# A change to a kernel

A Trainium2 kernel in raw Bass. Each change is traced through the code before it is run; then its result is given, and at the end why.

## The inputs

The reference program's inputs, by name, type and shape:

~~~text
L0_attn_hidden_states: float32 [8, 256, 128]
L0_attn_conv_w: float32 [128, 4]
L0_attn_Wq: float32 [128, 64]
L0_attn_Wk: float32 [128, 64]
L0_attn_Wv: float32 [128, 128]
L0_attn_Wb: float32 [128, 4]
L0_attn_Wg: float32 [128, 128]
L0_attn_norm_w: float32 [32]
L0_attn_Wo: float32 [128, 128]
L0_ffn_Wq: float32 [16, 64, 128]
L0_ffn_Wk: float32 [16, 64, 128]
L0_ffn_Wv: float32 [8, 64, 128]
L0_ffn_Ws: float32 [16, 8, 128]
L0_ffn_Wd: float32 [16, 8, 128]
L0_ffn_Wo: float32 [8, 128, 64]
~~~

## The kernel

This version passes the check below. Parts that the changes do not touch are left out, as marked.

~~~python
import concourse.bass as bass
from concourse import mybir
from contextlib import ExitStack
F32 = mybir.dt.float32
F32R = mybir.dt.float32r
ALU = mybir.AluOpType
ACT = mybir.ActivationFunctionType
X = mybir.AxisListType.X
B, L, C = 8, 256, 128
P = 128
NT = L // P
H, DH, E = 16, 64, 8
NQ, NL = 4, 32
DV1 = DH + 1
NPAIR = H * DH // P
HD, DK, DV, CH = 4, 16, 32, 64
DP = 32
LEVELS = 6
NEG_BIG = -3.0e38
CONSTS, POOL_STEPS, DVE_FFN, DVE_DELTA, MASKS = 14, 5, 21, 54, 5
EPS = 1e-5
SETUP_JOBS = [("Wg", 1), ("Wv", 0), ("Wqk0", 4), ("Wqk2", 5), ("Wqk1", 4), ("Wqk3", 5), ("Wo0", 4), ("Wo1", 5)]
BETWEEN = {0: ["v", "weights", "keep"], 1: ["xT", "aT"], 2: ["low", "gate", "pv0"], 3: [("qk", 0), "omix2"],
           4: [("qk", 2), "omix3"], 5: [("shift", 1), ("qk", 4)], 6: [("shift", 3), ("qk", 6)], 7: [("shift", 5), ("qk", 7), "vmix0"], 8: [("shift", 7)]}
AFTER = {2: [("top", 0), "omix0", "pv1", "omix1", ("top", 1), "sigmoids"], 3: [("top", 2), ("qk", 1)],
         4: [("shift", 0), ("top", 3), "mix", "res", ("qk", 3)],
         5: [("shift", 2), "pvT", ("qk", 5)], 6: [("shift", 4)],
         7: [("shift", 6), "vmix1", "stats"], 8: ["vmix2", "mT", "vmix3", "normalize"]}
STAGE_OF = {"weights": "output", "aT": "output", "res": "output", "keep": "attend", "v": "attend", "stats": "norm", "normalize": "norm"}
STAGE_OF.update({f"omix{j}": "output" for j in range(4)})
FFN_ORDER = []
for k in range(9):
    if k < 8:
        FFN_ORDER.append(("attend", ("scores", k)))
    FFN_ORDER += [(STAGE_OF.get(what, "front"), what) for what in BETWEEN.get(k, ())]
    if k:
        FFN_ORDER.append(("attend", ("values", k - 1)))
    FFN_ORDER += [(STAGE_OF.get(what, "front"), what) for what in AFTER.get(k, ())]
FFN_BANKS, side = {}, 0
for stage, what in FFN_ORDER:
    name, c = what if isinstance(what, tuple) else (what, None)
    if what == "mT":
        FFN_BANKS[what] = [("mT", 2)]
    elif what in ("xT", "gate", "pv0", "pv1", "res") or name == "qk" or name[1:4] == "mix":
        FFN_BANKS[what] = [(f"qk{c}" if name == "qk" else what, side)]
        side = 1 - side
# ... lines 47 to 52 left out
def ffn_jobs(stages):
    return [job for stage, what in FFN_ORDER if stage in stages for job in FFN_BANKS.get(what, ())]
INVERSE = [(w, k, t) for k in range(1, LEVELS)
           for w, t in ([("T", 0), ("T", 1), ("U", 0), ("V", 0), ("U", 1), ("V", 1)] if k < LEVELS - 1 else
                        [("T", 0), ("T", 1), ("V", 0), ("V", 1)])]
SCAN_AT = {0: ["S1"], 2: ["ws1"], 3: ["S2"], 4: ["ws2"], 6: ["S3"], 7: ["ws3"], 8: ["out"],
           9: ["square"], 13: ["gate"], 14: ["turn"], 16: ["residual"]}
FRONT_AT = {0: ["normalize"], 2: ["xT"], 3: ["conv3"], 4: ["conv2"], 5: ["conv1", "conv0"],
# ... lines 61 to 63 left out
DELTA_ORDER = [("scan", "start"), ("front", "stats")]
# ... lines 65 to 67 left out
DELTA_BANKS = {"S1": [("S1", 4)], "ws1": [("ws1", 5)], "S2": [("S2", 4)], "ws2": [("ws2", 5)], "S3": [("S3", 4)],
# ... lines 69 to 74 left out
def delta_jobs(stages, tag):
    return [(name + tag, b) for stage, step in DELTA_ORDER if stage in stages for name, b in DELTA_BANKS.get(step, ())]
def parts(order, marks):
    steps, taken, out = [what for _, what in order], set(), []
    for mark, extra in marks:
        part = set(steps[:steps.index(mark) + 1]) - taken
        taken |= part
        out.append((part, set(extra)))
    return out + [(set(steps) - taken, set())]
FIRST_INPUTS = {"xT", "low", "gate", "pv0", "pv1", ("top", 0), ("top", 1)}
CONVOLUTION = {"stats", "normalize", "xT", "conv3", "conv2", "conv1", "conv0", "silu"}
LAST_ATTENTION = parts(FFN_ORDER, [(("scores", 3), ["stats"]), (("scores", 4), ["normalize"]), (("values", 3), ["xT"]),
                                   (("scores", 5), ["conv3"]), (("values", 4), ["conv2"]), (("scores", 6), ["conv1", "conv0"]),
                                   (("scores", 7), ["silu"])])
LAST_MIX = parts(FFN_ORDER, [("omix0", ["proj", "norms"]), ("omix1", ["sigmoids0"]), ("omix2", ["sigmoids1"]), ("omix3", ["keys", "tq"])])
CONVOLVED = {what for _, what in DELTA_ORDER} - CONVOLUTION - set().union(*(extra for _, extra in LAST_MIX))
LAST_INVERSE = parts(DELTA_ORDER, [(INVERSE[0], ["stats"]), (INVERSE[1], ["normalize"]), (INVERSE[3], ["xT"]), (INVERSE[4], ["low", "gate"]),
                                   (INVERSE[7], ["pv0"]), (INVERSE[8], [("top", 0)]), (INVERSE[10], ["pv1", ("top", 1)]),
                                   (INVERSE[13], ["sigmoids"]), (INVERSE[14], [("top", 2)]), (INVERSE[16], [("top", 3)]),
                                   (INVERSE[19], ["mix"]), (INVERSE[21], ["pvT"])])
EARLY = set().union(*(extra for _, extra in LAST_INVERSE)) - {"stats", "normalize"}
EARLY_BANKS = [("xT", 6), ("gate", 7), ("pv0", 6), ("pv1", 7)]
LAST_SCAN = parts(DELTA_ORDER, [("S1", [("qk", 0)]), ("S2", [("qk", 1), ("shift", 0)]), ("S3", [("qk", 2), ("shift", 1)]),
                               ("ws3", [("qk", 3)]), ("out", [("shift", 2)]), ("square", [("shift", 3)]), ("gate", [("qk", 4)])])
FRONT_REST = {what for _, what in FFN_ORDER} - EARLY - set().union(*(extra for _, extra in LAST_SCAN))
class Chain:
    def __init__(self, eng, sem):
        self.eng, self.sem, self.base, self.i, self.per, self.n = eng, sem, 0, 0, 0, 0
    def loop(self, i, per):
        self.base, self.i, self.per, self.n = self.base + self.n, i, per, 0
    def end(self, times):
        assert self.n == self.per, self.n
        self.base, self.i, self.per, self.n = self.base + times * self.per, 0, 0, 0
    def link(self, ins):
        self.n += 1
        ins.then_inc(self.sem, 1)
        self.eng.wait_ge(self.sem, self.i * self.per + (self.base + self.n))
class Jobs:
    def __init__(self, jobs, base, times):
        self.base, self.per, self.at = dict(base), {b: 0 for b in range(8)}, {}
        for name, bank in jobs:
            self.at[name] = (bank, self.per[bank])
            self.per[bank] += 1
        self.end = {b: base[b] + times * self.per[b] for b in range(8)}
    def bank(self, name):
        return self.at[name][0]
    def before(self, name, i):
        bank, k = self.at[name]
        return i * self.per[bank] + (self.base[bank] + k)
    def done(self, name, i):
        bank, k = self.at[name]
        return i * self.per[bank] + (self.base[bank] + k + 1)
def build(nc, hid, conv_w, dWq, dWk, dWv, dWb, dWg, norm_w, dWo, fWq, fWk, fWv, fWs, fWd, fWo, out):
    with ExitStack() as ctx:
        def sb(name, shape, dt=F32):
            return ctx.enter_context(nc.sbuf_tensor(name, shape, dt))
        def sem(name):
            return ctx.enter_context(nc.semaphore(name))
        ident = sb("ident", [P, P])
        own16 = sb("own16", [P, 8])
        neg_half16 = sb("neg_half16", [P, NT * 2 * HD])
        tie = sb("tie", [P, E])
        self_f = sb("self_f", [P, H, P])
        sel = sb("sel", [P, H, P], F32R)
# ... lines 139 to 141 left out
        WgT = sb("WgT", [P, 2 * P])
        WoT = sb("WoT", [DH, E, P])
        x = sb("x", [P, B * NT, C])
        bdv = sb("bdv", [P, NL, 8, H])
        staged = bdv[:, :, :, :].rearrange("p l m h -> p (l m h)")
        wst = staged[:, 0:22 * C].rearrange("p (n c) -> p n c", c=C)
        wost = staged[:, 22 * C:22 * C + E * DH].rearrange("p (e d) -> p e d", d=DH)
        stat = sb("stat", [P, NT, 6])
        mv = sb("mv", [P, NT, 4])
# ... lines 151 to 166 left out
        sig = sb("sig", [P, NT, H, E])
        mix = sb("mix", [P, H, NT, E, 2])
        mixT = sb("mixT", [P, H, NL])
        pv = sb("pv", [P, NT, E, 2, DH])
        pvT = sb("pvT", [P, NL, DH])
        vm = sb("vm", [P, NL, DH])
        v = sb("v", [P, NT * H, DV1])
        negm = sb("negm", [P, NT, H])
        nmT = sb("nmT", [P, L], F32R)
        PT = sb("PT", [P, 4, NT, L])
        attn = sb("attn", [P, NT, H, DV1])
        rden = sb("rden", [P, NT * H])
        maskw = sb("maskw", [P, E, NT * H])
        maskT = sb("maskT", [P, E, NL])
        bdo = sb("bdo", [P, NL, 8, E])
        aT = sb("aT", [P, NL, DH])
        yT = sb("yT", [DH, NT, E, NQ, NL])
        convw = sb("convw", [P, 4])
        normw = sb("normw", [P, DV])
        dW = sb("dW", [P, 2 * HD * DK + 2 * HD * DV + HD])
        dWo_sb = sb("dWo_sb", [P, C])
        with nc.sbuf_tensor("qkh", [P, NPAIR, 2, L], F32R) as qkh, nc.sbuf_tensor("qkl", [P, NPAIR, 2, L], F32R) as qkl:
# ... lines 189 to 191 left out
        def over(tensor, at, *shape):
            n = 1
            for m in shape:
                n *= m
            names = "abcd"[:len(shape)]
            return tensor[:, at:at + n].rearrange(f"p ({' '.join(names)}) -> p {' '.join(names)}", **dict(zip(names, shape)))
# ... lines 198 to 210 left out
        TT = over(f_bdo, 0, NT, HD, P)
        WT = over(f_bdo, 1024, L)
        Uv = over(f_bdo, 1280, NT, P)
        U = over(f_bdo, 1536, NT, P)
        St = over(f_PT, 1536, 4, P)
        NPR = 2 * HD * DK + 2 * HD * DV + HD
# ... lines 217 to 224 left out
        hT = over(f_vm, 772, L)
        sqs = over(f_vm, 1028, NT, 2 * HD * DK)
        sg = over(f_vm, 1284, NT, HD * DV + HD)
        ss = over(f_vm, 1804, NT, 2 * HD)
        rn = over(f_vm, 1820, NT, 2 * HD)
        ms = over(f_vm, 1836, NT, HD)
        rr = over(f_vm, 1844, NT, HD)
        msc = over(f_vm, 1852, NT, HD)
        m3 = over(f_self, 0, 2, P)
        m0 = over(f_self, 384, P)
        mlev = over(f_self, 640, LEVELS - 1, P)
        mhead = over(f_self, 1280, P)
        bank = [ctx.enter_context(nc.psum_tensor(f"bank{b}", [P, 512], F32)) for b in range(8)]
        full = [sem(f"full{b}") for b in range(8)]
        free = [sem(f"free{b}") for b in range(8)]
        first_in = sem("first_in")
        hid_in = sem("hid_in")
        Wg_in = sem("Wg_in")
        Wv_in = sem("Wv_in")
        Wqk_in = sem("Wqk_in")
        Wo_in = sem("Wo_in")
        const_done = sem("const_done")
        wT_hi = sem("wT_hi")
        dve_step = sem("dve_step")
        pool_step = sem("pool_step")
        var_ready = sem("var_ready")
        rstd_ready = sem("rstd_ready")
        xn_ready = sem("xn_ready")
        xlo_ready = sem("xlo_ready")
        egate_ready = sem("egate_ready")
        mixT_ready = sem("mixT_ready")
        bdv_ready = sem("bdv_ready")
        pvT_ready = sem("pvT_ready")
        qkhi_ready = sem("qkhi_ready")
        v_ready = sem("v_ready")
        maskT_ready = sem("maskT_ready")
        bdo_ready = sem("bdo_ready")
        aT_ready = sem("aT_ready")
        masks_done = sem("masks_done")
        dw_in = sem("dw_in")
        sel_ready = sem("sel_ready")
        conv_ready = sem("conv_ready")
        hexp_ready = sem("hexp_ready")
# ... lines 268 to 277 left out
        stored = sem("stored")
        base = {b: 0 for b in range(8)}
        setup = Jobs(SETUP_JOBS, base, 1)
        def ffn_phase(base, early=()):
            phase = [Jobs([job for job in ffn_jobs(("front",)) if job[0] not in early], base, 1)]
            for stages, times in ((("attend", "front"), 1), (("attend", "front", "output"), B - 2), (("attend", "output"), 1), (("output",), 1)):
                phase.append(Jobs(ffn_jobs(stages), phase[-1].end, times))
            return phase
# ... lines 286 to 292 left out
        ffn.append(ffn_phase(delta[-1].end, [name for name, _ in EARLY_BANKS]))
        def layer(eng, ffn_turns, delta_turn, chain=None, setup_first=None, setup_rest=None, before_delta=None, before_first=None):
            def ffn_until_last(phase, turn):
                jobs = ffn[phase]
                turn(jobs[1], 0, 2, 1, 0, None)
                with eng.Fori(0, B - 3) as i:
                    if chain:
                        chain.loop(i, DVE_FFN)
                    turn(jobs[2], i, i + 3, i + 2, i + 1, i)
                if chain:
                    chain.end(B - 3)
                turn(jobs[2], B - 3, None, B - 1, B - 2, B - 3)
            turn = ffn_turns[0]
            turn(ffn[0][0], 0, 0, None, None, None)
            if setup_first:
                setup_first()
            turn(ffn[0][0], 0, None, 0, None, None, FIRST_INPUTS)
            if setup_rest:
                setup_rest()
            turn(ffn[0][0], 0, 1, 0, None, None, {what for _, what in FFN_ORDER} - FIRST_INPUTS)
            ffn_until_last(0, turn)
            if before_delta:
                before_delta()
            for ffn_part, front_part in LAST_ATTENTION:
                turn(ffn[0][3], 0, None, None, B - 1, B - 2, ffn_part)
                delta_turn(delta[0], 0, "", None, None, 0, 1, front_part)
            if before_first:
                before_first()
            for ffn_part, front_part in LAST_MIX:
                turn(ffn[0][4], 0, None, None, None, B - 1, ffn_part)
                delta_turn(delta[0], 0, "", None, None, 0, 1, front_part)
            delta_turn(delta[0], 0, "", None, None, 0, 1, CONVOLVED)
            delta_turn(delta[1], 0, "", 0, None, 1, 0)
            with eng.Fori(0, B // 2 - 1) as i:
                if chain:
                    chain.loop(i, DVE_DELTA)
                delta_turn(delta[2], i, "a", 2 * i + 1, 2 * i, 2 * i + 2, 1)
                delta_turn(delta[2], i, "b", 2 * i + 2, 2 * i + 1, 2 * i + 3, 0)
            if chain:
                chain.end(B // 2 - 1)
            turn = ffn_turns[1]
            for inverse_part, front_part in LAST_INVERSE:
                delta_turn(delta[3], 0, "", B - 1, B - 2, None, 1, inverse_part)
                turn(delta[3], 0, 0, 0, None, None, front_part)
            for scan_part, front_part in LAST_SCAN:
                delta_turn(delta[4], 0, "", None, B - 1, None, 0, scan_part)
                turn(ffn[1][0], 0, None, 0, None, None, front_part)
            turn(ffn[1][0], 0, 1, 0, None, None, FRONT_REST)
            ffn_until_last(1, turn)
            turn(ffn[1][3], 0, None, None, B - 1, B - 2)
            turn(ffn[1][4], 0, None, None, None, B - 1)
        CREDIT = {b: 0 if b < 2 else 1 for b in range(8)}
        def turn(eng, jobs, name, i):
            b = jobs.bank(name)
            n = jobs.before(name, i) + CREDIT[b]
            if isinstance(n, int) and n == 0:
                return
            eng.wait_ge(free[b], n)
        def filled(eng, jobs, name, i):
            eng.wait_ge(full[jobs.bank(name)], jobs.done(name, i))
        def moved(eng, jobs, name, i):
            b = jobs.bank(name)
            eng.wait_ge(free[b], jobs.done(name, i) + CREDIT[b])
        def all_moved(eng, jobs, names, i, but=None):
            last = {}
            for name in sorted(names, key=lambda name: jobs.at[name][1]):
                last[jobs.bank(name)] = name
            for b, name in last.items():
                if b != but:
                    moved(eng, jobs, name, i)
        def heads(h, part):
            return slice(DH * (h % 2), DH * (h % 2) + DH)
        block = ctx.enter_context(nc.Block())
        @block.sync
        def _(sp):
            sp.dma_start(x[:, 0:NT, :], hid[0:1].rearrange("b (n p) c -> p (b n) c", p=P)).then_inc(first_in, 16)
            sp.dma_start(wst[:, 0:8, :], fWq.rearrange("h d c -> (h d) c").rearrange("(n p) c -> p n c", p=P)).then_inc(Wqk_in, 16)
            sp.dma_start(wst[:, 8:16, :], fWk.rearrange("h d c -> (h d) c").rearrange("(n p) c -> p n c", p=P)).then_inc(Wqk_in, 16)
            sp.dma_start(wost[:, :, :], fWo.rearrange("e f d -> f e d")).then_inc(Wo_in, 16)
            sp.dma_start(x[:, NT:B * NT, :], hid[1:B].rearrange("b (n p) c -> p (b n) c", p=P)).then_inc(hid_in, 16)
            sp.dma_start(convw[:, :], conv_w).then_inc(dw_in, 16)
            sp.dma_start(normw[:, :], norm_w.unsqueeze(0).to_broadcast([P, DV])).then_inc(dw_in, 16)
            at = 0
            for w in (dWq, dWk, dWv, dWg, dWb):
                sp.dma_start(dW[:, at:at + w.shape[1]], w).then_inc(dw_in, 16)
                at += w.shape[1]
            sp.dma_start(dWo_sb[:, :], dWo).then_inc(dw_in, 16)
            cut = (B - 1) * NT
            moved(sp, ffn[1][3], "res", 0)
            sp.dma_start(out[0:B - 1].rearrange("b (n p) c -> p (b n) c", p=P), x[:, 0:cut, :]).then_inc(stored, 16)
            moved(sp, ffn[1][4], "res", 0)
            sp.dma_start(out[B - 1:B].rearrange("b (n p) c -> p (b n) c", p=P), x[:, cut:cut + NT, :]).then_inc(stored, 16)
            sp.wait_ge(stored, 2 * 16)
        @block.gpsimd
        def _(pool):
            step = Chain(pool, pool_step)
            pool.memset(neg_half16[:, :], -0.5).then_inc(const_done, 1)
            for e in range(E):
                pool.memset(tie[:, e:e + 1], float(E - e)).then_inc(const_done, 1)
            step.link(pool.memset(ident[:, :], 0.0))
            pool.affine_select(out=ident[:, :], in_=ident[:, :], compare_op=ALU.not_equal, fill=1.0,
                               base=0, pattern=[[-1, P]], channel_multiplier=1).then_inc(const_done, 1)
            step.link(pool.memset(own16[:, :], 1.0))
            step.link(pool.affine_select(out=own16[:, :], in_=own16[:, :], compare_op=ALU.is_ge, fill=0.0,
                                         base=0, pattern=[[-16, 8]], channel_multiplier=1))
            step.link(pool.affine_select(out=own16[:, :], in_=own16[:, :], compare_op=ALU.is_ge, fill=0.0,
                                         base=15, pattern=[[16, 8]], channel_multiplier=-1))
            step.link(pool.memset(self_f[:, :, :], 0.0))
            step.link(pool.affine_select(out=self_f[:, :, :], in_=self_f[:, :, :], compare_op=ALU.not_equal,
                                         fill=1.0, base=0, pattern=[[-1, H], [0, P]], channel_multiplier=1))
            pool.memset(mix[:, :, :, :, :], 0.0).then_inc(const_done, 1)
            pool.memset(pv[:, :, :, :, :], 0.0).then_inc(const_done, 1)
            pool.memset(v[:, :, DH:DV1], 1.0).then_inc(const_done, 1)
            pool.memset(nmT[:, :].bitcast(F32), 0.0).then_inc(const_done, 1)
            def masks():
                pool.wait_ge(sel_ready, 1)
                def keep(ap, base, pattern, channel, last=False):
                    ins = pool.affine_select(out=ap, in_=ap, compare_op=ALU.is_ge, fill=0.0, base=base, pattern=pattern,
                                             channel_multiplier=channel)
                    if last:
                        ins.then_inc(masks_done, 1)
                    else:
                        step.link(ins)
                step.link(pool.memset(m3[:, :, :], 1.0))
                step.link(pool.memset(m3[0:CH, :, CH:P], 0.0))
                keep(m3[:, 0, :], -1, [[1, P]], -1, True)
                keep(m3[:, 1, :], 0, [[1, P]], -1, True)
                step.link(pool.memset(mhead, 1.0))
                keep(mhead, 0, [[-DP, HD], [0, DV]], 1)
                keep(mhead, DP - 1, [[DP, HD], [0, DV]], -1, True)
                for k in range(1, LEVELS):
                    s, mask_k = 1 << k, mlev[:, k - 1, :]
                    halves = mask_k.rearrange("p (n two s) -> p n two s", two=2, s=s)
                    step.link(pool.memset(mask_k, 1.0))
                    step.link(pool.memset(halves[:, :, 1, :], 0.0))
                    keep(halves[:, :, 0, :], -s, [[-2 * s, P // (2 * s)], [0, s]], 1)
                    keep(halves[:, :, 0, :], 2 * s - 1, [[2 * s, P // (2 * s)], [0, s]], -1)
                step.link(pool.memset(m0, 0.0))
                odd = m0.rearrange("p (n two) -> p n two", two=2)[:, :, 1]
                step.link(pool.affine_select(out=odd, in_=odd, compare_op=ALU.not_equal, fill=1.0, base=0,
                                             pattern=[[-2, P // 2]], channel_multiplier=1))
                pool.wait_ge(const_done, CONSTS)
                pool.tensor_tensor(m0, ident[:, :], m0, ALU.subtract).then_inc(masks_done, 1)
                pool.tensor_tensor(mlev, ident[:, :].unsqueeze(1).to_broadcast([P, LEVELS - 1, P]), mlev, ALU.subtract).then_inc(masks_done, 1)
            def delta_turn(jobs, i, tag, inverse, scan, front, s, part=None):
                AA, XX = AA_of[1 - s], XX_of[1 - s]
                for stage, what in DELTA_ORDER:
                    if part is not None and what not in part:
                        continue
                    if stage == "front" and front is not None:
                        if what == "stats":
                            pool.wait_ge(var_ready, front + (B + 1))
                            pool.tensor_tensor(rstd[:, :], vare[:, :], neg_half16[:, 0:NT], ALU.pow).then_inc(rstd_ready, 1)
                        elif what == "norms":
                            pool.wait_ge(ss_ready, front + 1)
                            pool.tensor_tensor(rn[:, :, :], ss[:, :, :], neg_half16[:, :].rearrange("p (n g) -> p n g", n=NT),
                                               ALU.pow).then_inc(rn_ready, 1)
                    if stage == "scan" and scan is not None and what == "square":
                        pool.wait_ge(ms_ready, scan + 1)
                        pool.tensor_tensor(rr[:, :, :], ms[:, :, :], neg_half16[:, 0:NT * HD].rearrange("p (n g) -> p n g", n=NT),
                                           ALU.pow).then_inc(rr_ready, 1)
            def ffn_turn(phase):
                def turn_of(jobs, i, norm, front, attend, output, part=None):
                    for stage, what in FFN_ORDER:
                        if part is not None and what not in part:
                            continue
                        if norm is not None and what == "stats":
                            pool.wait_ge(var_ready, norm + (2 * phase * B + 1))
                            pool.tensor_tensor(rstd[:, :], vare[:, :], neg_half16[:, 0:NT], ALU.pow).then_inc(rstd_ready, 1)
                        elif stage == "front" and front is not None:
                            if what == "mix":
                                pool.wait_ge(mixT_ready, front + (phase * B + 1))
                                for j in range(0, NL, 8):
                                    pool.tensor_tensor(bdv[:, j:j + 8, :, :],
                                                       mixT[:, :, j:j + 8].rearrange("p h l -> p l h").unsqueeze(2).to_broadcast([P, 8, 8, H]),
                                                       own16[:, :].unsqueeze(1).unsqueeze(3).to_broadcast([P, 8, 8, H]),
                                                       ALU.mult).then_inc(bdv_ready, 1)
                        elif output is not None and what == "weights":
                            pool.wait_ge(maskT_ready, output + (phase * B + 1))
                            for j in range(0, NL, 8):
                                pool.tensor_tensor(bdo[:, j:j + 8, :, :],
                                                   maskT[:, :, j:j + 8].rearrange("p e l -> p l e").unsqueeze(2).to_broadcast([P, 8, 8, E]),
                                                   own16[:, :].unsqueeze(1).unsqueeze(3).to_broadcast([P, 8, 8, E]),
                                                   ALU.mult).then_inc(bdo_ready, 1)
                return turn_of
            layer(pool, (ffn_turn(0), ffn_turn(1)), delta_turn, setup_rest=masks)
        @block.vector
        def _(dve):
            step = Chain(dve, dve_step)
            for b in range(2, 8):
                dve.sem_inc(free[b], 1)
            def setup_first():
                dve.wait_ge(const_done, CONSTS)
            def setup_rest():
                dve.wait_ge(pool_step, POOL_STEPS)
                dve.tensor_copy(sel[:, :, :], self_f[:, :, :]).then_inc(sel_ready, 1)
                for n, j in enumerate((0, 2, 1, 3)):
                    b = setup.bank(f"Wqk{j}")
                    dve.wait_ge(wT_hi, n + 1)
                    dve.tensor_tensor(WTl[:, 4 * j:4 * j + 4, :], bank[b][:, :].rearrange("p (n c) -> p n c", c=P),
                                      WTh[:, 4 * j:4 * j + 4, :].bitcast(F32), ALU.subtract).then_inc(free[b], 1)
                dve.wait_ge(hid_in, 16)
            def layer_stats(i):
                for t in range(NT):
                    last = dve.bn_stats(stat[:, t, :], x[:, bass.ds(i * NT + t, 1), :].rearrange("p a c -> p (a c)"))
                step.link(last)
                dve.tensor_tensor(mv[:, :, 0], stat[:, :, 1], stat[:, :, 4], ALU.add)
                dve.tensor_tensor(mv[:, :, 1], stat[:, :, 1], stat[:, :, 4], ALU.subtract)
                step.link(dve.tensor_tensor(mv[:, :, 2], stat[:, :, 2], stat[:, :, 5], ALU.add))
                dve.tensor_scalar(mean[:, :], mv[:, :, 0], 0.5, None, ALU.mult)
                dve.scalar_tensor_tensor(mv[:, :, 3], mv[:, :, 1], 0.25, mv[:, :, 1], ALU.mult, ALU.mult)
                step.link(dve.tensor_scalar(mv[:, :, 2], mv[:, :, 2], 1.0 / C, EPS, ALU.mult, ALU.add))
                dve.tensor_tensor(vare[:, :], mv[:, :, 2], mv[:, :, 3], ALU.add).then_inc(var_ready, 1)
            def normalize(i, ln):
                dve.wait_ge(rstd_ready, ln + 1)
                for t in range(NT):
                    dve.tensor_scalar(xn[:, t, :], x[:, bass.ds(i * NT + t, 1), :].rearrange("p a c -> p (a c)"),
                                      mean[:, t:t + 1], rstd[:, t:t + 1], ALU.subtract, ALU.mult).then_inc(xn_ready, 1)
            def delta_turn(jobs, i, tag, inverse, scan, front, s, part=None):
                qk_w, v_w = 2 * HD * DK, HD * DV
                def heads_over(ap, width):
                    return ap.unsqueeze(3).to_broadcast([P, NT, HD, width])
                def by_head(ap, width):
                    return ap.rearrange("p n (h d) -> p n h d", d=width)
# ... lines 517 to 619 left out
                if inverse is not None and (part is None or "Uv" in part):
                    moved(dve, jobs, f"Uv{tag}", i)
            def ffn_turn(phase):
                def turn_of(jobs, i, norm, front, attend, output, part=None):
                    n = None if front is None else front + phase * B
                    def groups(ap):
                        return ap.unsqueeze(2).to_broadcast([P, 64, E])
                    ties = tie[:, :].unsqueeze(1).to_broadcast([P, 64, E])
                    def top_two(part):
                        if part == 0:
# ... lines 630 to 646 left out
                    def value_sigmoids():
                        dve.wait_ge(egate_ready, n + 1)
                        step.link(dve.tensor_scalar(sig[:, :, :, :], egate[:, :, :, :], 1.0, None, ALU.add))
                        step.link(dve.reciprocal(sig[:, :, :, :], sig[:, :, :, :]))
                    def value_mix():
                        step.link(dve.tensor_tensor(mix[:, :, :, :, 0].rearrange("p h n e -> p n h e"), mask[:, :, 0, :, :],
                                                    sig[:, :, :, :], ALU.mult))
                        dve.transpose(mixT[:, :, :], mix[:, :, :, :, :].rearrange("p h n e x -> p h (n e x)")).then_inc(mixT_ready, 1)
                    def values_turned():
                        all_moved(dve, jobs, ("pv0", "pv1"), i)
                        dve.transpose(pvT[:, :, :].rearrange("p l d -> p d l"),
                                      pv[:, :, :, :, :].rearrange("p n e x d -> p d (n e x)")).then_inc(pvT_ready, 1)
                    def low_part(c):
                        b = jobs.bank(f"qk{c}")
                        dve.wait_ge(qkhi_ready, NPAIR * n + (c + 1))
                        dve.tensor_tensor(qkl[:, c, :, :], bank[b][:, :].rearrange("p (a t) -> p a t", a=2),
                                          qkh[:, c, :, :].bitcast(F32), ALU.subtract).then_inc(free[b], 1)
                    def head_max(h):
                        b = jobs.bank(f"S{h}")
                        filled(dve, jobs, f"S{h}", i)
                        dve.tensor_reduce(negm[:, :, h], bank[b][:, :].rearrange("p (n j) -> p n j", n=NT),
                                          X, ALU.max, negate=True).then_inc(free[b], 1)
# ... lines 669 to 686 left out
                    def output_step(what):
# ... lines 688 to 693 left out
                        elif what == "aT":
                            dve.transpose(aT[:, :, :].rearrange("p l d -> p d l"),
                                          attn[:, :, :, 0:DH].rearrange("p n h d -> p d (n h)")).then_inc(aT_ready, 1)
                        elif what == "res":
                            xi = x[:, bass.ds(output * NT, NT), :]
# ... lines 699 to 701 left out
                    for stage, what in FFN_ORDER:
# ... lines 703 to 714 left out
                        elif attend is not None and what == "v":
                            dve.transpose(v[:, :, 0:DH].rearrange("p g d -> p d g"),
                                          vm[:, :, :].rearrange("p l d -> p d l")).then_inc(v_ready, 1)
                    if front is not None and (part is None or "vmix3" in part):
# ... lines 719 to 723 left out
            def past_zeros():
                dve.wait_ge(masks_done, MASKS)
                dve.wait_ge(dw_in, 8 * 16)
            def more_zeros():
                for qkp in qkp_of:
                    step.link(dve.memset(qkp[:, :, :, :, DK:DP], 0.0))
                step.link(dve.memset(St[:, 0, :], 0.0))
            dve.wait_ge(first_in, 16)
            layer(dve, (ffn_turn(0), ffn_turn(1)), delta_turn, step, setup_first, setup_rest, past_zeros, more_zeros)
        @block.scalar
        def _(act):
            act.dma_start(wst[:, 20, :], fWs.rearrange("h e c -> (h e) c")).then_inc(Wg_in, 16)
            act.dma_start(wst[:, 21, :], fWd.rearrange("h e c -> (h e) c")).then_inc(Wg_in, 16)
            act.dma_start(wst[:, 16:20, :], fWv.rearrange("h d c -> (h d) c").rearrange("(n p) c -> p n c", p=P)).then_inc(Wv_in, 16)
            def setup_first():
                filled(act, setup, "Wg", 0)
                act.activation(WgT[:, :], bank[1][:, 0:2 * P], ACT.Copy).then_inc(free[1], 1)
                filled(act, setup, "Wv", 0)
                act.activation(WvT[:, :], bank[0][:, :], ACT.Copy).then_inc(free[0], 1)
            def setup_rest():
                for j in (0, 2, 1, 3):
                    filled(act, setup, f"Wqk{j}", 0)
                    act.activation(WTh[:, 4 * j:4 * j + 4, :], bank[setup.bank(f"Wqk{j}")][:, :].rearrange("p (n c) -> p n c", c=P),
                                   ACT.Copy).then_inc(wT_hi, 1)
                for j in range(2):
                    b = setup.bank(f"Wo{j}")
                    filled(act, setup, f"Wo{j}", 0)
                    act.activation(WoT[:, 4 * j:4 * j + 4, :], bank[b][0:DH, :].rearrange("p (n c) -> p n c", c=P),
                                   ACT.Copy).then_inc(free[b], 1)
            def ffn_turn(phase):
                def turn_of(jobs, i, norm, front, attend, output, part=None):
                    def read(name):
                        filled(act, jobs, name, i)
                        return bank[jobs.bank(name)]
                    def freeing(name):
                        return free[jobs.bank(name)]
                    def probabilities(h):
                        o = read(f"ST{h}")
                        if h >= 4:
                            filled(act, jobs, f"at{h // 2 - 2}", i)
                        act.activation(PT[:, h % 4, :, :], o[:, :].rearrange("p (n t) -> p n t", n=NT),
                                       ACT.Exp, scale=DH ** -0.5).then_inc(freeing(f"ST{h}"), 1)
                    def attn_out(g):
                        act.activation(attn[:, :, 2 * g:2 * g + 2, :].rearrange("p n h d -> p h n d"),
                                       read(f"at{g}")[:, 0:4 * DV1].rearrange("p (h n d) -> p h n d", h=2, n=NT),
                                       ACT.Copy).then_inc(freeing(f"at{g}"), 1)
                    def high_part(c):
                        act.activation(qkh[:, c, :, :], read(f"qk{c}")[:, :].rearrange("p (a t) -> p a t", a=2),
                                       ACT.Copy).then_inc(qkhi_ready, 1)
                    def expert_values(t):
                        act.activation(pv[:, t, :, 0, :], read(f"pv{t}")[:, :].rearrange("p (e d) -> p e d", d=DH),
                                       ACT.Copy).then_inc(freeing(f"pv{t}"), 1)
                    def front_step(what):
                        name, c = what if isinstance(what, tuple) else (what, None)
# ... lines 778 to 790 left out
                        elif name[0:4] == "vmix":
                            j = int(name[4])
                            act.activation(vm[:, 8 * j:8 * j + 8, :], read(name)[:, :].rearrange("p (l d) -> p l d", d=DH),
                                           ACT.Copy).then_inc(freeing(name), 1)
                        elif what == "mT":
                            act.activation(nmT[0:H, :], read("mT")[0:H, 0:L], ACT.Copy).then_inc(freeing("mT"), 1)
                    for stage, what in FFN_ORDER:
                        if part is not None and what not in part:
# ... lines 799 to 810 left out
                        elif output is not None and name[0:4] == "omix":
                            j = int(name[4])
                            act.activation(yT[:, :, :, :, 8 * j:8 * j + 8].rearrange("p n e q l -> p q (n e) l"),
                                           read(name)[0:DH, :].rearrange("p (l q c) -> p q c l", q=NQ, c=NT * E),
                                           ACT.Copy).then_inc(freeing(name), 1)
                return turn_of
            def delta_turn(jobs, i, tag, inverse, scan, front, s, part=None):
                XX, qkT = XX_of[s], qkT_of[1 - s]
                def out_of(job):
                    filled(act, jobs, job + tag, i)
                    return bank[jobs.bank(job + tag)]
                def freeing(job):
                    return free[jobs.bank(job + tag)]
                for stage, what in DELTA_ORDER:
                    if part is not None and what not in part:
                        continue
                    if stage == "inverse" and inverse is not None:
                        if what[0] in ("U", "V") and what != "Uv":
                            (w, k, t), job = what, f"{what[0]}{what[1]}{what[2]}"
                            act.activation(XX[:, HD * t:HD * t + HD, 0 if w == "U" else 1, :],
                                           out_of(job)[:, :].rearrange("p (h t) -> p h t", h=HD), ACT.Copy).then_inc(freeing(job), 1)
                        elif what == "WT":
                            act.activation(WT[:, :], out_of("WT")[:, 0:L], ACT.Copy).then_inc(freeing("WT"), 1)
                        elif what == "Uv":
                            act.activation(Uv[:, :, :].rearrange("p n m -> p (n m)"), out_of("Uv")[:, 0:L], ACT.Copy).then_inc(freeing("Uv"), 1)
                    elif stage == "scan" and scan is not None:
                        if what == "out":
                            for t in range(NT):
                                act.activation(o_sb[:, t, :], out_of(f"o{t}")[:, 0:P], ACT.Copy).then_inc(freeing(f"o{t}"), 1)
                        elif what == "turn":
                            act.activation(yT_d[:, :], out_of("yT")[:, 0:L], ACT.Copy).then_inc(freeing("yT"), 1)
                    elif stage == "front" and front is not None:
                        if what == "xT":
                            act.activation(xpad[:, 3:3 + L], out_of("xT")[:, 0:L], ACT.Copy).then_inc(freeing("xT"), 1)
                        elif what == "conv0":
                            act.wait_ge(conv_ready, front + 1)
                            act.activation(hexp[:, :], hacc[:, :], ACT.Exp, scale=-1.0).then_inc(hexp_ready, 1)
                        elif what == "proj":
                            for t in range(NT):
                                act.activation(pr[:, t, :], out_of(f"proj{t}")[:, 0:NPR], ACT.Copy).then_inc(freeing(f"proj{t}"), 1)
                            moved(act, jobs, f"proj0{tag}", i)
                            moved(act, jobs, f"proj1{tag}", i)
                            act.activation(sg[:, :, :], pr[:, :, NPR - HD * DV - HD:NPR], ACT.Exp, scale=-1.0).then_inc(gexp_ready, 1)
                        elif what == "tq":
                            for t in range(NT):
                                act.activation(qkT[:, t, :, :].rearrange("p w t -> p (w t)"), out_of(f"tq{t}")[:, 0:3 * P],
                                               ACT.Copy).then_inc(freeing(f"tq{t}"), 1)
            layer(act, (ffn_turn(0), ffn_turn(1)), delta_turn, None, setup_first, setup_rest)
        @block.tensor
        def _(pe):
            pe.wait_ge(const_done, CONSTS)
            def weights_turned(job, source, at, n, rows=P):
                turn(pe, setup, job, 0)
                b = setup.bank(job)
                for k in range(n):
                    last = pe.transpose(bank[b][0:rows, P * k:P * k + P], source[:, at + k, :], ident[:, :])
                last.then_inc(full[b], 1)
            def setup_first():
                pe.wait_ge(Wg_in, 2 * 16)
                weights_turned("Wg", wst, 20, 2)
                pe.wait_ge(Wv_in, 16)
                weights_turned("Wv", wst, 16, 4)
            def setup_rest():
                pe.wait_ge(Wqk_in, 2 * 16)
                for j in (0, 2, 1, 3):
                    weights_turned(f"Wqk{j}", wst, 4 * j, 4)
                pe.wait_ge(Wo_in, 16)
                for j in range(2):
                    weights_turned(f"Wo{j}", wost, 4 * j, 4, DH)
                moved(pe, setup, "Wqk1", 0)
                moved(pe, setup, "Wqk3", 0)
            def ffn_turn(phase):
                def turn_of(jobs, i, norm, front, attend, output, part=None):
                    def out_of(name):
                        turn(pe, jobs, name, i)
                        return bank[jobs.bank(name)]
                    def done(last, name):
                        last.then_inc(full[jobs.bank(name)], 1)
                    def inputs_turned():
                        o = out_of("xT")
                        pe.wait_ge(xn_ready, 2 * front + (4 * phase * B + 2))
                        for t in range(NT):
                            last = pe.transpose(o[:, P * t:P * t + P], xn[:, t, :], ident[:, :])
                        done(last, "xT")
                    def gates():
                        moved(pe, jobs, "xT", i)
                        o = out_of("gate")
                        for t in range(NT):
                            last = pe.matmul(o[:, 2 * P * t:2 * P * t + 2 * P], xT[:, P * t:P * t + P], WgT[:, :], start=True, stop=True)
                        done(last, "gate")
                    def expert_values(t):
                        o = out_of(f"pv{t}")
                        done(pe.matmul(o[:, :], xT[:, P * t:P * t + P], WvT[:, :], start=True, stop=True), f"pv{t}")
                    def project(c):
                        o = out_of(f"qk{c}")
                        for a in range(2):
                            w, oa = NPAIR * a + c, o[:, L * a:L * a + L]
                            pe.matmul(oa, WTh[:, w, :], xTh[:, :], start=True, stop=False)
                            pe.matmul(oa, WTh[:, w, :], xTl[:, :], start=False, stop=False)
                            last = pe.matmul(oa, WTl[:, w, :], xTh[:, :], start=False, stop=True)
                        done(last, f"qk{c}")
                    def shift_scores(h):
                        o, r, c = out_of(f"S{h}"), heads(h, 0), h // 2
                        for t in range(NT):
                            last = pe.matmul(o[:, L * t:L * t + L], qkh[r, c, 0, P * t:P * t + P], qkh[r, c, 1, :], start=True, stop=True)
                        done(last, f"S{h}")
                    def scores(h):
                        o, r, c = out_of(f"ST{h}"), heads(h, 0), h // 2
                        for t in range(NT):
                            ot, tj = o[:, L * t:L * t + L], slice(P * t, P * t + P)
                            pe.matmul(ot, qkh[r, c, 1, tj], qkh[r, c, 0, :], start=True, stop=False)
                            pe.matmul(ot, qkh[r, c, 1, tj], qkl[r, c, 0, :], start=False, stop=False)
                            pe.matmul(ot, qkl[r, c, 1, tj], qkh[r, c, 0, :], start=False, stop=False)
                            last = pe.matmul(ot, sel[:, h, :], nmT[:, :], start=False, stop=True)
                        done(last, f"ST{h}")
                    def attended(h):
                        g = h // 2
                        o = out_of(f"at{g}") if h % 2 == 0 else bank[jobs.bank(f"at{g}")]
                        moved(pe, jobs, f"ST{h}", i)
                        for t in range(NT):
                            ot = o[:, (2 * (h % 2) + t) * DV1:(2 * (h % 2) + t + 1) * DV1]
                            for tj in range(NT):
                                last = pe.matmul(ot, PT[:, h % 4, tj, P * t:P * t + P], v[:, H * tj + h, :],
                                                 start=(tj == 0), stop=(tj == NT - 1))
                        if h % 2:
                            done(last, f"at{g}")
                    def front_step(what):
# ... lines 938 to 952 left out
                        elif name[0:4] == "vmix":
# ... lines 954 to 958 left out
                            for k in range(8):
                                last = pe.matmul(o[:, DH * k:DH * k + DH], bdv[:, 8 * j + k, :, :].rearrange("p m h -> p (m h)"),
                                                 pvT[:, 8 * j + k, :], start=True, stop=True)
                            done(last, name)
# ... lines 963 to 968 left out
                    def output_step(what):
                        if what[0:4] == "omix":
# ... lines 971 to 975 left out
                            for k in range(8):
                                last = pe.matmul(o[0:DH, DH * k:DH * k + DH], aT[:, 8 * j + k, :],
                                                 bdo[:, 8 * j + k, :, :].rearrange("p m e -> p (m e)"), start=True, stop=True)
                            done(last, what)
# ... lines 980 to 1006 left out
                return turn_of
            def delta_turn(jobs, i, tag, inverse, scan, front, s, part=None):
                def out_of(job):
                    turn(pe, jobs, job + tag, i)
                    return bank[jobs.bank(job + tag)]
                def done(last, job):
                    last.then_inc(full[jobs.bank(job + tag)], 1)
                def wait_moved(job):
                    moved(pe, jobs, job + tag, i)
# ... lines 1016 to 1125 left out
_INS = ["L0_attn_hidden_states", "L0_attn_conv_w", "L0_attn_Wq", "L0_attn_Wk", "L0_attn_Wv", "L0_attn_Wb", "L0_attn_Wg",
        "L0_attn_norm_w", "L0_attn_Wo", "L0_ffn_Wq", "L0_ffn_Wk", "L0_ffn_Wv", "L0_ffn_Ws", "L0_ffn_Wd", "L0_ffn_Wo"]
def kernel(**inputs):
# ... lines 1129 to 1133 left out
    for name in _INS:
        a = np.ascontiguousarray(inputs[name])
        arrays[name] = a
        args.append(nc.dram_tensor(name, a.shape, mybir.dt.from_np(a.dtype), kind="ExternalInput").ap())
    args.append(nc.dram_tensor("out", (B, L, C), F32, kind="ExternalOutput").ap())
# ... lines 1139 to 1142 left out
~~~

## The check

Each version is built for the chip and then run in the instruction-level simulator with its race detector on. The run must end, and the outputs must be finite and agree with the reference within bounds. A version can fail by a data race, a semaphore race, a deadlock, NaN or inf, wrong values, a read of memory that it has not written, or a refusal by the build. The simulator fills memory that was never written with NaN and refuses most reads of bytes that still belong to an earlier tile. The race detector takes semaphore waits and drains, with what follows from them, as order. Queue order serves between TensorE's matmuls and transposes, except in the row-tile case below; on another engine it does not order a compute instruction's write after an earlier compute instruction's read, whatever the distance. It also counts as data races, when nothing orders them, two engines on one PSUM bank and 32-partition quadrant, reads included; two matmuls from different row tiles of one tiling mode into one bank and quadrant; and two Pool instructions in which different Q7 cores both read or both write the same 16 partitions, the cores being counted from each operand's start partition. A wait on an engine's compute instruction covers its earlier compute instructions. Most reads of SBUF or PSUM bytes last written under another tensor's name are refused, padding included.

## Change 1, to the kernel above

~~~diff
--- before.py
+++ after.py
@@ -17,7 +17,7 @@
 DP = 32
 LEVELS = 6
 NEG_BIG = -3.0e38
-CONSTS, POOL_STEPS, DVE_FFN, DVE_DELTA, MASKS = 14, 5, 21, 54, 5
+CONSTS, POOL_STEPS, DVE_FFN, DVE_DELTA, MASKS = 13, 6, 21, 54, 5
 EPS = 1e-5
 SETUP_JOBS = [("Wg", 1), ("Wv", 0), ("Wqk0", 4), ("Wqk2", 5), ("Wqk1", 4), ("Wqk3", 5), ("Wo0", 4), ("Wo1", 5)]
 BETWEEN = {0: ["v", "weights", "keep"], 1: ["xT", "aT"], 2: ["low", "gate", "pv0"], 3: [("qk", 0), "omix2"],
@@ -243,6 +243,7 @@
         Wv_in = sem("Wv_in")
         Wqk_in = sem("Wqk_in")
         Wo_in = sem("Wo_in")
+        ident_ready = sem("ident_ready")
         const_done = sem("const_done")
         wT_hi = sem("wT_hi")
         dve_step = sem("dve_step")
@@ -387,25 +388,27 @@
         def _(pool):
             step = Chain(pool, pool_step)
             pool.memset(neg_half16[:, :], -0.5).then_inc(const_done, 1)
-            for e in range(E):
-                pool.memset(tie[:, e:e + 1], float(E - e)).then_inc(const_done, 1)
             step.link(pool.memset(ident[:, :], 0.0))
             pool.affine_select(out=ident[:, :], in_=ident[:, :], compare_op=ALU.not_equal, fill=1.0,
-                               base=0, pattern=[[-1, P]], channel_multiplier=1).then_inc(const_done, 1)
-            step.link(pool.memset(own16[:, :], 1.0))
-            step.link(pool.affine_select(out=own16[:, :], in_=own16[:, :], compare_op=ALU.is_ge, fill=0.0,
-                                         base=0, pattern=[[-16, 8]], channel_multiplier=1))
-            step.link(pool.affine_select(out=own16[:, :], in_=own16[:, :], compare_op=ALU.is_ge, fill=0.0,
-                                         base=15, pattern=[[16, 8]], channel_multiplier=-1))
-            step.link(pool.memset(self_f[:, :, :], 0.0))
-            step.link(pool.affine_select(out=self_f[:, :, :], in_=self_f[:, :, :], compare_op=ALU.not_equal,
-                                         fill=1.0, base=0, pattern=[[-1, H], [0, P]], channel_multiplier=1))
-            pool.memset(mix[:, :, :, :, :], 0.0).then_inc(const_done, 1)
-            pool.memset(pv[:, :, :, :, :], 0.0).then_inc(const_done, 1)
-            pool.memset(v[:, :, DH:DV1], 1.0).then_inc(const_done, 1)
-            pool.memset(nmT[:, :].bitcast(F32), 0.0).then_inc(const_done, 1)
+                               base=0, pattern=[[-1, P]], channel_multiplier=1).then_inc(ident_ready, 1)
+            def constants():
+                for e in range(E):
+                    pool.memset(tie[:, e:e + 1], float(E - e)).then_inc(const_done, 1)
+                pool.memset(pv[:, :, :, :, :], 0.0).then_inc(const_done, 1)
+                pool.memset(mix[:, :, :, :, :], 0.0).then_inc(const_done, 1)
+                pool.memset(v[:, :, DH:DV1], 1.0).then_inc(const_done, 1)
+                pool.memset(nmT[:, :].bitcast(F32), 0.0).then_inc(const_done, 1)
+                step.link(pool.memset(own16[:, :], 1.0))
+                step.link(pool.affine_select(out=own16[:, :], in_=own16[:, :], compare_op=ALU.is_ge, fill=0.0,
+                                             base=0, pattern=[[-16, 8]], channel_multiplier=1))
+                step.link(pool.affine_select(out=own16[:, :], in_=own16[:, :], compare_op=ALU.is_ge, fill=0.0,
+                                             base=15, pattern=[[16, 8]], channel_multiplier=-1))
+                step.link(pool.memset(self_f[:, :, :], 0.0))
+                step.link(pool.affine_select(out=self_f[:, :, :], in_=self_f[:, :, :], compare_op=ALU.not_equal,
+                                             fill=1.0, base=0, pattern=[[-1, H], [0, P]], channel_multiplier=1))
             def masks():
                 pool.wait_ge(sel_ready, 1)
+                pool.wait_ge(ident_ready, 1)
                 def keep(ap, base, pattern, channel, last=False):
                     ins = pool.affine_select(out=ap, in_=ap, compare_op=ALU.is_ge, fill=0.0, base=base, pattern=pattern,
                                              channel_multiplier=channel)
@@ -431,7 +434,6 @@
                 odd = m0.rearrange("p (n two) -> p n two", two=2)[:, :, 1]
                 step.link(pool.affine_select(out=odd, in_=odd, compare_op=ALU.not_equal, fill=1.0, base=0,
                                              pattern=[[-2, P // 2]], channel_multiplier=1))
-                pool.wait_ge(const_done, CONSTS)
                 pool.tensor_tensor(m0, ident[:, :], m0, ALU.subtract).then_inc(masks_done, 1)
                 pool.tensor_tensor(mlev, ident[:, :].unsqueeze(1).to_broadcast([P, LEVELS - 1, P]), mlev, ALU.subtract).then_inc(masks_done, 1)
             def delta_turn(jobs, i, tag, inverse, scan, front, s, part=None):
@@ -475,7 +477,7 @@
                                                    own16[:, :].unsqueeze(1).unsqueeze(3).to_broadcast([P, 8, 8, E]),
                                                    ALU.mult).then_inc(bdo_ready, 1)
                 return turn_of
-            layer(pool, (ffn_turn(0), ffn_turn(1)), delta_turn, setup_rest=masks)
+            layer(pool, (ffn_turn(0), ffn_turn(1)), delta_turn, setup_first=constants, setup_rest=masks)
         @block.vector
         def _(dve):
             step = Chain(dve, dve_step)
@@ -483,6 +485,7 @@
                 dve.sem_inc(free[b], 1)
             def setup_first():
                 dve.wait_ge(const_done, CONSTS)
+                dve.wait_ge(ident_ready, 1)
             def setup_rest():
                 dve.wait_ge(pool_step, POOL_STEPS)
                 dve.tensor_copy(sel[:, :, :], self_f[:, :, :]).then_inc(sel_ready, 1)
@@ -858,7 +861,7 @@
             layer(act, (ffn_turn(0), ffn_turn(1)), delta_turn, None, setup_first, setup_rest)
         @block.tensor
         def _(pe):
-            pe.wait_ge(const_done, CONSTS)
+            pe.wait_ge(ident_ready, 1)
             def weights_turned(job, source, at, n, rows=P):
                 turn(pe, setup, job, 0)
                 b = setup.bank(job)
@@ -870,6 +873,7 @@
                 weights_turned("Wg", wst, 20, 2)
                 pe.wait_ge(Wv_in, 16)
                 weights_turned("Wv", wst, 16, 4)
+                pe.wait_ge(const_done, CONSTS)
             def setup_rest():
                 pe.wait_ge(Wqk_in, 2 * 16)
                 for j in (0, 2, 1, 3):
~~~

### Trace

1. The diff, hunk by hunk.
 - `CONSTS` 14 to 13, `POOL_STEPS` 5 to 6: thresholds on `const_done` and `pool_step`.
 - New semaphore `ident_ready`.
 - Pool prologue: `neg_half16` and `ident` stay; the last `ident` write now increments `ident_ready`. The writes of `tie`, `pv`, `mix`, `v`, `nmT`, `own16`, `self_f` move into `constants()`, with `pv` before `mix` and the four memsets before `own16`.
 - `masks()`: gains a wait on `ident_ready`, loses the wait on `const_done`.
 - `layer(pool, ...)` gets `setup_first=constants`.
 - Vector `setup_first` also waits on `ident_ready`.
 - Tensor engine: opening wait becomes `ident_ready`; the `const_done` wait moves to the end of `setup_first`.

2. Count of `const_done`. The old code gives 1 (`neg_half16`) + 8 (`tie`) + 1 (`ident`) + 4 = 14. The new code gives 1 + 8 + 4 (`pv`, `mix`, `v`, `nmT`) = 13. The threshold is the total, so no subset of increments meets it. `ident_ready` receives one increment and every wait is for 1. Both counts agree.

3. Count of `pool_step`. Links in order: `ident` memset 1; `own16` memset 2, selects 3 and 4; `self_f` memset 5, select 6. The old threshold of 5 sat below the sixth link. It was harmless, since the old Vector queue had already met `const_done` 14, and the last four memsets stood behind the wait for link 6. Now `const_done` reaches 13 before `own16` begins, so it says nothing about `self_f`. Does `sel` copy a half-made `self_f`? `dve.wait_ge(pool_step, POOL_STEPS)` now asks for 6, which is the select's own completion. Could link 7, in `masks()`, disturb that wait? It stands behind `pool.wait_ge(sel_ready, 1)`, and that comes from the copy after the wait. The order is closed both ways.

4. Numbers inside the pool chain. `link` waits for `i * per + base + n`, with i, per and base all 0 on Pool, because `layer` receives `chain=None`. The waits are 1, then 2 to 6, then 7 onward in `masks()`. Moving calls into a function does not alter `n`. Each link waits before the next instruction, so the read-modify selects on `own16` and `self_f` see finished data.

5. Pool order in `layer`. The first call is `turn(ffn[0][0], 0, 0, None, None, None)`: norm = 0, so Pool waits `var_ready >= 1` and runs the `pow` on `neg_half16`. Is `neg_half16` written and ordered? Its memset precedes the `ident` memset, whose link wait covers earlier Pool instructions. That matters, as the Trainium skill's GPSIMD page says consecutive Pool instructions are no barrier between cores; here the partitions also match. Vector gives `var_ready` in its own first turn after `first_in`, with no constant needed. The printed `normalize` then waits for `rstd_ready >= 1`, which Pool gives before entering `constants()`. Parts of the Vector `turn_of` are left out; the printed functions for this turn use no moved constant.

6. Is there a cycle? Pool: first turn, `constants()` (waits only on its own links), FIRST_INPUTS turn (neither `stats` nor `mix` is in it, norm and output are None), then `masks()` waiting for `sel_ready`. Vector: first turn, `const_done` 13, `ident_ready` 1, FIRST_INPUTS turn, `pool_step` 6, copy to `sel`. Tensor: `ident_ready`, Wg and Wv transposes, `const_done` 13, input transposes. ACT drains banks 1 and 0 in its `setup_first`. The increments each waiter needs come from queues that do not stand behind it. Nothing circular appears.

7. Tensor reads of `ident` now begin before the other constants are finished. `weights_turned("Wg", wst, 20, 2)` reads `wst` after `Wg_in` 32 and `ident` after `ident_ready` 1. The increment hangs on the select that completes `ident`, and its memset was linked. The transposes write bank 1, then bank 0; both start with credit 0 and need no wait. The concurrent Pool writes in `constants()` go to `tie`, `pv`, `mix`, `v`, `nmT`, `own16`, `self_f`, none of which is a transpose operand. `wst` lives in `bdv`, a different tensor.

8. Late memsets against the writers that follow.
 - `pv`: ACT writes `pv[:, t, :, 0, :]` after `filled` for `pv0`. That matmul is issued on the Tensor queue after `const_done` 13, so the memset precedes it through the full semaphore.
 - `nmT`: ACT writes rows 0 to 15 after `mT` is full, later on the same Tensor queue.
 - `mix`: Vector's `value_mix` runs after its own `setup_first` wait. The swap with `pv` is irrelevant under a full-count wait.
 - `v`: column `DH` is memset only; Vector's transpose writes 0:DH, also after its wait.
 - `tie`: read in `top_two`, partly left out, whose call belongs to turns with front set, hence after `setup_first`.
 The ACT queue has no direct constant wait, yet these chains pass through Tensor instructions behind the wait.

9. Tensor reads of constants: `v` with its ones column, `nmT` and `sel` in `attended` and `scores`. The first two follow the `const_done` wait. For `sel`, `setup_rest` ends with `moved(pe, setup, "Wqk1", 0)` and `Wqk3`; the Vector subtractions that increment those frees come after the `sel` copy in Vector's queue, and a wait covers the engine's earlier instructions. This did not depend on `const_done`.

10. `own16` is read by Pool in `mix` and `weights`, well after the link waits 2 to 4 in the same queue. It no longer precedes `const_done`; would another engine read it? No printed line does so.

11. `masks()` lost its `const_done` wait. What it protected is `ident` in the two final subtractions. `pool.wait_ge(ident_ready, 1)` stands before them in the same queue. `m0` and `mlev` operands were linked. The alias `f_self` over `self_f` is entered only after `sel_ready`, which follows both the select (link 6) and the Vector read of it. `past_zeros` still expects 5 of `masks_done`: two from `m3`, one from `mhead`, one each from `m0` and `mlev`.

12. Legality: no instruction has new operands, shape or engine; one semaphore is added. `constants` is defined before `layer` calls it, and `layer` accepts `setup_first`.

13. Weighing. The riskiest new access is the `self_f` copy into `sel`, no longer shielded by `const_done`; `POOL_STEPS` = 6 closes it. Second is ACT's write to `pv` over a later memset, closed by `pe.wait_ge(const_done, CONSTS)` ahead of the input matmuls. The left-out lines leave a small doubt. The forecast is that the version passes.

Verdict before the run: it passes the check (chance of passing: 95 in 100).

### Result

The version passed the check.

## Why change 1 passed

A near version failed with a data race:

~~~text
RaceCondition: Single-core race (core 0)
READ(self_f) without proper synchronization with prior op WRITE(self_f) which is Pool instruction #26, but this READ is only synchronized with Pool instructions through #25.
Prior Instruction I-100 :  PL TensorScalarAffineSelect out=[dt.float32@self_f_set:[[2048, 128], [1, 2048]]] in=[R[Pool_val_1065353216_101], dt.float32@self_f_set:[[2048, 128], [1, 2048]]] base=0 pattern=[[-1, 16], [0, 128]] channel_multiplier=1 compare_op=AluOpType.not_equal fill_value=nan  update:S[pool_step]++1
[cut]
~~~

From that version to this one:

~~~diff
--- before.py
+++ after.py
@@ -18,5 +18,5 @@
 LEVELS = 6
 NEG_BIG = -3.0e38
-CONSTS, POOL_STEPS, DVE_FFN, DVE_DELTA, MASKS = 13, 5, 21, 54, 5
+CONSTS, POOL_STEPS, DVE_FFN, DVE_DELTA, MASKS = 13, 6, 21, 54, 5
 EPS = 1e-5
 SETUP_JOBS = [("Wg", 1), ("Wv", 0), ("Wqk0", 4), ("Wqk2", 5), ("Wqk1", 4), ("Wqk3", 5), ("Wo0", 4), ("Wo1", 5)]
~~~

The weakest place is the Vector copy of `self_f` into `sel`. In the earlier kernel the four last memsets stood after `step.link` number 6, so meeting `const_done` 14 already implied a finished `self_f`; `POOL_STEPS` of 5 was enough only because of that. The change puts those memsets in front of `own16`, so 13 increments of `const_done` no longer cover `self_f`.

The order now rests on `dve.wait_ge(pool_step, POOL_STEPS)` alone. Recounted, the links are: `ident` memset 1, `own16` 2, 3 and 4, `self_f` memset 5, its select 6. With 6 the wait needs the select. Link 7 lies behind `pool.wait_ge(sel_ready, 1)`.

The near version differs in that one number, 5. Its message names the select, `update:S[pool_step]++1`, as Pool instruction #26, and says the read is synchronized only through #25. That is the wait for link 5, one short. The part of the message that is printed names the read's tensor but not the reading instruction; the `sel` copy is the likely one.

The deciding rule is the check's: a semaphore wait orders only what its count covers. The counts come from the code.

On a chip. No chip run of this version is shown, and a pass in the simulator leaves that open.

The trace in hindsight. The forecast was right. Step 3 decided it: the old 5 leaned on `const_done`, and 6 replaces that cover. One phrase there is too strong: "Now `const_done` reaches 13 before `own16` begins". Nothing waits between the `nmT` memset and the `own16` memset, and the skill's GPSIMD page lets a core start the next Pool instruction while others finish. The true bound is the wait for link 2, so 13 is reached before the second `own16` instruction and still before `self_f`; the conclusion stands.

Step 8 on `tie` and step 11's "alias `f_self` over `self_f`" rest on lines left out. The pass settles, for the simulator, the doubts about `pv`, `mix`, `tie` and a cycle.

To carry over. When memsets that increment one semaphore are moved ahead of a linked chain, recount which chain results that semaphore's full value used to cover, and check that each reader's other threshold reaches the link that completes what it reads.
